# A change to a kernel

A Trainium2 kernel in Tile. Each change is traced through the code before it is run; then its result is given, and at the end why.

## The inputs

From the reference program:

~~~python
kernel_name = 'mk_decoder_postln_d2_seqx_r8_086ed8'
~~~

The reference program's inputs, by name, type and shape:

~~~text
x: float32 [32, 56, 128]
ctx_1024: float32 [32, 1500, 128]
L0_attn_wq: float32 [128, 128]
L0_attn_bq: float32 [128]
L0_attn_wk: float32 [128, 128]
L0_attn_bk: float32 [128]
L0_attn_wv: float32 [128, 128]
L0_attn_bv: float32 [128]
L0_attn_wo: float32 [128, 128]
L0_attn_bo: float32 [128]
L0_xattn_Wk: float32 [128, 128]
L0_xattn_Wv: float32 [128, 128]
L0_xattn_bv: float32 [128]
L0_xattn_Wq: float32 [128, 128]
L0_xattn_bq: float32 [128]
L0_xattn_Wo: float32 [128, 128]
L0_xattn_bo: float32 [128]
L0_ffn_w_up: float32 [8, 512, 128]
L0_ffn_w_down: float32 [8, 128, 512]
L0_ffn_b_up: float32 [8, 512]
L0_ffn_b_down: float32 [8, 128]
L0_ffn_w_router: float32 [8, 128]
L1_attn_ln_g: float32 [128]
L1_attn_ln_b: float32 [128]
L1_attn_mix_w: float32 [128, 1, 3]
L1_attn_mix_b: float32 [128]
L1_attn_Wi: float32 [128, 128]
L1_attn_bi: float32 [128]
L1_attn_Wsin: float32 [128, 32]
L1_attn_bsin: float32 [32]
L1_attn_Wd: float32 [128, 32]
L1_attn_bd: float32 [32]
L1_attn_Wsel: float32 [128, 32]
L1_attn_bsel: float32 [32]
L1_attn_Wso: float32 [32, 128]
L1_attn_bso: float32 [128]
L1_attn_Wg: float32 [128, 128]
L1_attn_bg: float32 [128]
L1_attn_Wout: float32 [128, 128]
L1_attn_bout: float32 [128]
L1_xattn_ln_gamma: float32 [128]
L1_xattn_ln_beta: float32 [128]
L1_xattn_w_q: float32 [128, 1024]
L1_xattn_w_kv: float32 [128, 2048]
L1_xattn_w_out: float32 [1024, 128]
L1_xattn_b_out: float32 [128]
L1_xattn_gate: float32 [1]
L1_ffn_shared_gate: float32 [256, 128]
L1_ffn_shared_up: float32 [256, 128]
L1_ffn_shared_down: float32 [128, 256]
L1_ffn_gate_w: float32 [8, 128, 256]
L1_ffn_up_w: float32 [8, 128, 256]
L1_ffn_down_w: float32 [8, 256, 128]
L1_ffn_router_w: float32 [8, 128]
L1_ffn_routing_bias: float32 [8]
~~~

## The kernel

This version passes the check below. Parts that the changes do not touch are left out, as marked.

~~~python
import math
from contextlib import ExitStack
import concourse.bass as bass
import concourse.tile as tile
from concourse import mybir
from concourse.masks import make_identity
from concourse._compat import with_exitstack
F32 = mybir.dt.float32
AF = mybir.ActivationFunctionType
ALU = mybir.AluOpType
AX = mybir.AxisListType
B, S, D, SK = 32, 56, 128, 1500
TP = 2 * S
NPAIR = B // 2
NJ = 2
G = 2 * NJ
T = NJ * TP
GROUPS = [[0], [1]] + [[p, p + 1] for p in range(2, NPAIR, 2)]
NG = len(GROUPS)
H0, DH0, WIN = 16, 8, 32
H1, DH1 = 16, 64
E = 8
U0, U1 = 512, 256
SD = 32
PK, CK = 125, 12
PSPLIT = 112
NS, CS = 3, 4
EPS = 1e-5
TAIL = 96
NEG = -1.0e30
SQ = [
    "wq0", "wk0", "wv0", "wo0", "xq0", "xk0", "xv0", "xo0", "wi1", "wg1", "wout1",
]
C_SIN = len(SQ) * D
C_DEC = C_SIN + SD
C_SEL = C_DEC + SD
C_R0 = C_SEL + SD
C_R1 = C_R0 + E
N_SQ = C_R1 + E
VEC = [
    "bq0", "bk0", "bv0", "xbq0", "xbv0", "lng1", "lnb1", "mixb1", "mw0", "mw1", "mw2",
    "bi1", "bg1", "bso1", "xg1", "xb1",
]
C_BUP = len(VEC)
N_VEC = C_BUP + E * U0 // D
SVEC = ["bsin1", "bdec1", "bsel1"]
ROW = ["bo0", "xbo0", "bout1", "xbo1"]
C_RB = len(ROW) * D
C_GATE = C_RB + E
N_ROW = C_GATE + 1
CYCLE = 1 / 2400
MATMUL_MIN, TRANSPOSE = 0.23, 0.145
PRE_US, POST_US, PAIR_US = 71.3, 31.0, 78.5
PROJECT_US = 3.6
BLOCKS = ((0, 512), (512, 384))
@with_exitstack
def decoder_kernel(
    ctx: ExitStack,
    tc: tile.TileContext,
    x: bass.AP,
    mem: bass.AP,
    sq_w: bass.AP,
    vecs: bass.AP,
    svecs: bass.AP,
    rows: bass.AP,
    wup0: bass.AP,
    wdn0: bass.AP,
    bdn0: bass.AP,
    wso1: bass.AP,
    heads1: bass.AP,
    shared1: bass.AP,
    gate1: bass.AP,
    up1: bass.AP,
    down1: bass.AP,
    out: bass.AP,
):
    nc = tc.nc
    PSUM = bass.MemoryType.PSUM
    P = 128
    NQ = H1 * S
    const = ctx.enter_context(tc.tile_pool(name="const", bufs=1))
    p_s = ctx.enter_context(tc.tile_pool(name="p_s", bufs=3, space=PSUM))
    p_v = ctx.enter_context(tc.tile_pool(name="p_v", bufs=2, space=PSUM))
    p_t = ctx.enter_context(tc.tile_pool(name="p_t", bufs=1, space=PSUM))
    p_f = ctx.enter_context(tc.tile_pool(name="p_f", bufs=2, space=PSUM))
    dram = ctx.enter_context(tc.tile_pool(name="dram", bufs=1, space=bass.MemoryType.DRAM))
    place = {"aside": None}
    def bank(pool, tag):
        if pool is p_f and place["aside"]:
            pool, tag = p_s, "s"
        return pool.tile([P, 512], F32, tag=tag, name=tag)
    class Aside:
        def __init__(self, parts):
            self.parts = [[t, 0] for t in parts]
            self.slots, self.turn = {}, {}
        def tile(self, shape, tag, bufs):
            n = math.prod(shape[1:])
            if tag not in self.slots:
                self.slots[tag], self.turn[tag] = [], 0
                for _ in range(bufs):
                    part = next(p for p in self.parts if p[1] + n <= p[0].shape[1])
                    self.slots[tag].append(part[0][:, part[1] : part[1] + n])
                    part[1] += n
            t = self.slots[tag][self.turn[tag]]
            self.turn[tag] = (self.turn[tag] + 1) % len(self.slots[tag])
            t = t[: shape[0]]
            if len(shape) == 3:
                t = t.rearrange("p (a b) -> p a b", a=shape[1])
            return t
    class Shelf:
        def __init__(self, name, bufs):
            self.pool, self.bufs = ctx.enter_context(tc.tile_pool(name=name, bufs=bufs)), bufs
        def tile(self, shape, dtype, tag, name, bufs=None):
            if place["aside"]:
                return place["aside"].tile(shape, tag, bufs or self.bufs)
            return self.pool.tile(shape, dtype, tag=tag, name=name, bufs=bufs or self.bufs)
    clock = {"pe": 0.0}
    def mm(ps, lhsT, rhs, start=True, stop=True):
        nc.tensor.matmul(ps, lhsT=lhsT, rhs=rhs, start=start, stop=stop)
        n = math.prod(rhs.shape[1:])
        k, m = lhsT.shape[0], math.prod(lhsT.shape[1:])
        part = 0.5 if k <= 32 else 0.25 if m <= 32 else 0.5 if m <= 64 else 1.0
        clock["pe"] += part * max(4 * n * CYCLE + 0.016, MATMUL_MIN)
    def tr(ps, in_):
        k = in_.shape[0]
        nc.tensor.transpose(ps, in_, ident[:k, :k])
        clock["pe"] += TRANSPOSE
    x_first = [const.tile([TP, D], F32, name=f"x_first{i}") for i in range(2)]
    for i, t in enumerate(x_first):
        nc.scalar.dma_start(t, x[i * TP : (i + 1) * TP, :])
    ident = const.tile([P, P], F32, name="ident")
    make_identity(nc, ident)
    sq = const.tile([P, N_SQ], F32, name="sq")
    vec = const.tile([P, N_VEC], F32, name="vec")
    nc.sync.dma_start(vec, vecs)
    nc.sync.dma_start(sq[:, : 4 * D], sq_w[:, : 4 * D])
    row = const.tile([P, N_ROW], F32, name="row")
    nc.sync.dma_start(row, rows.to_broadcast([P, N_ROW]))
    svec = const.tile([SD, len(SVEC)], F32, name="svec")
    nc.sync.dma_start(svec, svecs)
    wso = const.tile([SD, D], F32, name="wso")
    nc.sync.dma_start(wso, wso1)
    bdn = const.tile([E, D], F32, name="bdn")
    nc.sync.dma_start(bdn, bdn0)
    w_sh = const.tile([P, 3 * U1], F32, name="w_sh")
    m1 = const.tile([P, H1, D], F32, name="m1")
    n1 = const.tile([P, H1, D], F32, name="n1")
    cxN = [const.tile([PK, CK, D + 1], F32, name=f"cxN{i}") for i in range(2)]
    amN = [const.tile([PK, CK, D + 1], F32, name=f"amN{i}") for i in range(2)]
    amT = const.tile([P, CK * PK], F32, name="amT")
    memT = [dram.tile([P, CK * PK], F32, tag=f"memT{b}", name=f"memT{b}") for b in range(B)]
    qo = [const.tile([P, 2, NQ], F32, name=f"qo{i}") for i in range(3)]
    qpad0 = const.tile([P, G, 64], F32, name="qpad")
    nc.gpsimd.memset(qpad0, 0.0)
    hp0 = const.tile([P, G, S + 2], F32, name="hp")
    def load_context(t, b):
        rows_of = mem[b].rearrange("(p c) d -> p c d", p=PK)
        for lo, hi in ((0, PSPLIT), (PSPLIT, PK)):
            nc.sync.dma_start(t[lo:hi, :, :D], rows_of[lo:hi])
    def sqw(name):
        i = SQ.index(name)
        return sq[:, i * D : (i + 1) * D]
    def vcol(name):
        i = VEC.index(name)
        return vec[:, i : i + 1]
    def rowb(name):
        i = ROW.index(name)
        return row[:TP, i * D : (i + 1) * D]
    hmask = const.tile([P, H0], F32, name="hmask")
    nc.gpsimd.memset(hmask, 1.0)
    nc.gpsimd.affine_select(
        out=hmask, in_=hmask, compare_op=ALU.is_ge, fill=0.0, base=0,
        pattern=[[-DH0, H0]], channel_multiplier=1,
    )
    nc.gpsimd.affine_select(
        out=hmask, in_=hmask, compare_op=ALU.is_ge, fill=0.0, base=DH0 - 1,
        pattern=[[DH0, H0]], channel_multiplier=-1,
    )
    hmask4 = const.tile([P, 4], F32, name="hmask4")
    nc.vector.tensor_reduce(hmask4, hmask.rearrange("p (g r) -> p r g", g=4), AX.X, ALU.max)
    vmask = const.tile([TP, 2, 32], F32, name="vmask")
    nc.gpsimd.memset(vmask, 1.0)
    lower = const.tile([TP, 2, 32], F32, name="lower")
    nc.gpsimd.memset(lower, 1.0)
    for t, first in ((vmask, 0), (lower, 1)):
        for base, sign in ((-first * DH0, 1), ((first + 1) * DH0 - 1, -1)):
            nc.gpsimd.affine_select(
                out=t, in_=t, compare_op=ALU.is_ge, fill=0.0, base=base,
                pattern=[[-sign * 2 * DH0, 2], [sign, 32]], channel_multiplier=0,
            )
    for t, base, mult in ((vmask, S - 1, -1), (lower, -S, 1)):
        nc.gpsimd.affine_select(
            out=t, in_=t, compare_op=ALU.is_ge, fill=0.0, base=base,
            pattern=[[0, 2], [0, 32]], channel_multiplier=mult,
        )
    nc.gpsimd.tensor_tensor(vmask, vmask, lower, ALU.add)
    wmask = const.tile([P, S], F32, name="wmask")
    nc.gpsimd.memset(wmask, 0.0)
    for b in range(2):
        for base, step, mult in ((WIN, -1, 1), (WIN, 1, -1)):
            nc.gpsimd.affine_select(
                out=wmask[64 * b : 64 * b + 64], in_=wmask[64 * b : 64 * b + 64],
                compare_op=ALU.is_ge, fill=NEG, base=base,
                pattern=[[step, S]], channel_multiplier=mult,
            )
    eid = const.tile([TP, NJ, E], F32, name="eid")
    eid_far = const.tile([TP, NJ, E], F32, name="eid_far")
    mhalf = const.tile([P, 1], F32, name="mhalf")
    tgate = const.tile([P, 1], F32, name="tgate")
    gbias = const.tile([TP, D], F32, name="gbias")
    hbg = const.tile([P, 1], F32, name="hbg")
    hsv = const.tile([SD, len(SVEC)], F32, name="hsv")
    hwso = const.tile([SD, D], F32, name="hwso")
    def late_constants():
        for t in (*cxN, *amN):
            nc.gpsimd.memset(t[:, :, D : D + 1], 1.0)
        nc.gpsimd.iota(
            eid, pattern=[[0, NJ], [1, E]], base=0, channel_multiplier=0,
            allow_small_or_imprecise_dtypes=True,
        )
        nc.gpsimd.tensor_scalar(eid_far, eid, float(E), None, ALU.add)
        nc.gpsimd.memset(mhalf, -0.5)
        nc.scalar.activation(tgate, row[:, C_GATE : C_GATE + 1], AF.Tanh)
        nc.gpsimd.tensor_scalar(gbias, rowb("xbo1"), tgate[:TP], None, ALU.mult)
        nc.gpsimd.tensor_scalar(hbg, vcol("bg1"), 0.5, None, ALU.mult)
        nc.gpsimd.tensor_scalar(hsv, svec, 0.5, None, ALU.mult)
        nc.gpsimd.tensor_scalar(hwso, wso, 0.5, None, ALU.mult)
        nc.gpsimd.memset(hp0, 0.0)
    def fold_heads(hw):
        for dst, a, b, sc in ((m1, 0, 1, DH1**-0.5), (n1, 2, 3, 1.0)):
            for q in range(2):
                for par in range(2):
                    ps = bank(p_v, "v")
                    r0 = par * DH1
                    for i in range(4):
                        mm(
                            ps[:, i * D : (i + 1) * D],
                            hw[r0 : r0 + DH1, a, 4 * q + i, :],
                            hw[r0 : r0 + DH1, b, 4 * q + i, :],
                        )
                    nc.vector.tensor_scalar_mul(
                        dst[:, 8 * q + par : 8 * q + 8 : 2, :],
                        ps.rearrange("p (h d) -> p h d", h=4), sc,
                    )
                    yield
    sbig = ctx.enter_context(tc.tile_pool(name="sbig", bufs=1))
    mid = Shelf("mid", 1)
    work = Shelf("work", 2)
    tiny = Shelf("tiny", 4)
    wst = ctx.enter_context(tc.tile_pool(name="wst", bufs=2))
    def here(tile, tag):
        return place["aside"].tile(tile.shape, tag, 1) if place["aside"] else tile
    def contexts_0():
        return amN if place["aside"] else cxN
    def wide_tile(tag, n=T, bufs=1):
        return work.tile([P, T], F32, tag=tag, name=tag, bufs=bufs)[:, :n]
    def tok_tile(tag, bufs=2):
        return work.tile([TP, D], F32, tag=tag, name=tag, bufs=bufs)
    def big_tile(i):
        return mid.tile([P, H0 * TP], F32, tag=f"big{i}", name=f"big{i}")
    def hidden_tile():
        return mid.tile([P, U0 // D, T], F32, tag="hT", name="hT", bufs=2)
    def pair(t, j):
        return t[:, j * TP : (j + 1) * TP]
    def linear(lhsT, rhs, n, m=P):
        ps = bank(p_f, "f")
        mm(ps[:m, :n], lhsT, rhs)
        return ps[:m, :n]
    def affine(out, in_, bias, scale=1.0):
        nc.scalar.activation(out, in_, AF.Identity, bias=bias, scale=scale)
    def transposed(tiles):
        ps = bank(p_f, "f")
        for j, t in enumerate(tiles):
            tr(pair(ps, j), t)
        return ps[:, : len(tiles) * TP]
    def to_features(tiles, tag):
        t = wide_tile(tag)[:, : len(tiles) * TP]
        nc.vector.tensor_copy(t, transposed(tiles))
        return t
    def moments(r):
        st = tiny.tile([TP, 6], F32, tag="st", name="st")
        nc.vector.bn_stats(st, r)
        mv = tiny.tile([TP, 2], F32, tag="mv", name="mv", bufs=8)
        nc.vector.bn_aggr(mv, st)
        return mv
    def root(mv, mul, add):
        rs = tiny.tile([TP, 1], F32, tag="rs", name="rs", bufs=8)
        nc.vector.tensor_scalar(rs, mv[:, 1:2], mul, add, ALU.mult, ALU.add)
        nc.gpsimd.tensor_tensor(rs, rs, mhalf[:TP], ALU.pow)
        return rs
    def scaled(r, mv, rs, tag, bufs=2):
        y = tok_tile(tag, bufs)
        nc.vector.tensor_scalar(y, r, mv[:, 0:1], rs, ALU.subtract, ALU.mult)
        return y
    def measure(r):
        mv = moments(r)
        return r, mv, root(mv, 1.0, EPS)
    def normalize(r, tag, bufs=2):
        return scaled(*measure(r), tag, bufs)
    def measure_twice(r):
        mv = moments(r)
        return r, mv, root(mv, 1.0 + EPS, EPS * EPS), root(mv, 1.0, EPS)
    def normalized_twice(ms, tag, bufs=2):
        hs = [scaled(r, mv, rs, "h") for r, mv, rs, _ in ms]
        return [(scaled(r, mv, rs, tag, bufs), h) for (r, mv, _, rs), h in zip(ms, hs)]
    def plus(a, b, tag="r"):
        r = tok_tile(tag)
        nc.vector.tensor_tensor(r, a, b, ALU.add)
        return r
    def ahead(a, b, tag="res", bufs=2):
        r = tok_tile(tag, bufs)
        nc.gpsimd.tensor_tensor(r, a, b, ALU.add)
        return r
    obias = const.tile([TP, D], F32, name="obias")
    made, late = [], []
    def make_obias():
        nc.vector.tensor_tensor(
            obias, linear(vcol("bv0").to_broadcast([P, TP]), sqw("wo0"), D, TP), rowb("bo0"), ALU.add
        )
    HOP, NORM, LOAD = 2.5, 6.0, 14.0
    class Gelu(float):
        pass
    table = {"gelu": True}
    def self_attention(xs):
        nj, nt, nb = len(xs), len(xs) * TP, 2 * len(xs)
        n_s, n_t = H0 * S, H0 // 2 * P
        sa, sta = big_tile(0), big_tile(1)
        xd = sta[:, n_t : n_t + 2 * nt].rearrange("p (b r s) -> p b r s", b=nb, r=2)
        nc.vector.tensor_copy(
            xd,
            transposed(xs).rearrange("p (b s) -> p b s", b=nb)
            .unsqueeze(2).to_broadcast([P, nb, 2, S]),
        )
        xT = xd[:, :, 0, :]
# ... lines 335 to 338 left out
        yield HOP
        qpad = here(qpad0, "qpad")[:, :nb]
        kT, oT = wide_tile("kT0", nt), wide_tile("oT0", nt)
        affine(
            qpad[:, :, :S],
            linear(sqw("wq0"), xT, nt).rearrange("p (b s) -> p b s", b=nb), vcol("bq0"),
        )
        yield 0
# ... lines 347 to 349 left out
        for j in range(nj):
            v = hidden_tile().rearrange("p u t -> p (u t)")[:TP, : 2 * H0 // 2 * 32]
            v = v.rearrange("p (i r f) -> p i r f", i=8, r=2)
            ps = bank(p_f, "f")
            for b in range(2):
                xb = xd[:, 2 * j + b].rearrange("p r s -> p (r s)")
                mm(ps[:TP, b * D : (b + 1) * D], xb, sqw("wv0"))
            nc.vector.tensor_tensor(
                v,
                ps[:TP, : 2 * D].rearrange("p (i f) -> p i f", i=8)
                .unsqueeze(2).to_broadcast([TP, 8, 2, 32]),
                vmask.unsqueeze(1).to_broadcast([TP, 8, 2, 32]),
                ALU.mult,
            )
            kb = mid.tile([P, 4, TP], F32, tag="kb", name="kb", bufs=2)
            kb = kb.rearrange("p r t -> p (r t)").rearrange("p (b r k) -> p b r k", b=2, r=4)
            nc.gpsimd.tensor_tensor(
                kb,
                pair(kT, j).rearrange("p (b k) -> p b k", b=2)
                .unsqueeze(2).to_broadcast([P, 2, 4, S]),
                hmask4.unsqueeze(1).unsqueeze(3).to_broadcast([P, 2, 4, S]),
                ALU.mult,
            )
# ... lines 373 to 379 left out
        for j in range(nj):
            s = sa[:, j * n_s : (j + 1) * n_s]
            s3 = s.rearrange("p (h k) -> p h k", h=H0)
            mx = tiny.tile([P, H0], F32, tag="mx16", name="mx16")
            for q in range(2):
                pss = []
                for i in (2 * q, 2 * q + 1):
                    r = slice(32 * i, 32 * i + 32)
                    ps = bank(p_f, "f")
                    for b in range(2):
                        mm(
# ... lines 391 to 394 left out
                for i, ps in zip((2 * q, 2 * q + 1), pss):
                    nc.vector.scalar_tensor_tensor(
                        s3[:, 4 * i : 4 * i + 4, :],
                        ps[:, :w].rearrange("p (h k) -> p h k", h=4),
                        DH0**-0.5,
                        wmask.unsqueeze(1).to_broadcast([P, 4, S]),
                        ALU.mult, ALU.add,
                    )
                c = slice(8 * q, 8 * q + 8)
                nc.vector.tensor_reduce(mx[:, c], s3[:, c, :], AX.X, ALU.max)
                nc.vector.tensor_tensor(
                    s3[:, c, :], s3[:, c, :],
                    mx[:, c].unsqueeze(2).to_broadcast([P, 8, S]), ALU.subtract,
                )
                nc.scalar.activation(
# ... lines 410 to 413 left out
        for j in range(nj):
# ... lines 415 to 417 left out
            for i in range(2):
                ps = bank(p_f, "f")
                for h in range(4):
                    c = (4 * i + h) * 2 * S
                    tr(ps[:TP, h * P : (h + 1) * P], s[:, c : c + 2 * S])
                nc.scalar.copy(st[:, i * 512 : (i + 1) * 512], ps[:TP])
                yield 0
            yield HOP
            pz = bank(p_f, "f")
            for r in range(2):
                for i in range(4):
# ... lines 429 to 431 left out
                    )
            po = bank(p_f, "f")
            for b in range(2):
                for r in range(2):
# ... lines 436 to 442 left out
            rz = work.tile([P, TP], F32, tag="o0", name="o0", bufs=1)
# ... lines 444 to 457 left out
    def load_x0(pp):
        cxN = contexts_0()
        for i in range(2):
            b = 2 * pp + i
            load_context(cxN[i], b)
    def cross_attention_0(xs, g):
        nj, nt, nb = len(xs), len(xs) * TP, 2 * len(xs)
        cxN, qpad = contexts_0(), here(qpad0, "qpad")[:, :nb]
        xT = to_features(xs, "xT")
        res = [ahead(t, rowb("xbo0")) for t in xs]
# ... lines 468 to 471 left out
        nc.scalar.mul(
            qpad[:, :, :S],
            linear(sqw("xk0"), qp, nt).rearrange("p (b s) -> p b s", b=nb),
            1.0 / math.sqrt(D),
        )
        w = CS * PK
        for p in range(nj):
            cxT = [big_tile(i) for i in range(2)]
            for i in range(2):
                for k in range(NS):
                    ps = bank(p_f, "f")
                    for c in range(CS):
                        tr(ps[:, c * PK : (c + 1) * PK], cxN[i][:, k * CS + c, :D])
                    copy = nc.vector.tensor_copy if k == 1 else nc.scalar.copy
                    copy(cxT[i][:, k * w : (k + 1) * w], ps[:, :w])
                    yield 0
                nc.sync.dma_start(memT[2 * GROUPS[g][p] + i], cxT[i][:, : CK * PK])
            yield 0.4
            pr = cxT[0]
            mx = tiny.tile([P, NS], F32, tag="mx", name="mx")
            for k in range(NS):
                ps = bank(p_f, "f")
                for i in range(2):
                    mm(
                        ps[64 * i : 64 * i + 64, :w], qpad[:, 2 * p + i, :],
                        cxT[i][:, k * w : (k + 1) * w],
                    )
                nc.scalar.copy(pr[:, k * w : (k + 1) * w], ps[:, :w])
                nc.vector.tensor_reduce(
                    mx[:, k : k + 1], pr[:, k * w : (k + 1) * w], AX.X, ALU.max
                )
                yield 0
            nm = tiny.tile([P, 1], F32, tag="nm", name="nm")
            nc.vector.tensor_reduce(nm, mx, AX.X, ALU.max, negate=True)
            for k in range(NS):
                nc.scalar.activation(
                    pr[:, k * w : (k + 1) * w], pr[:, k * w : (k + 1) * w], AF.Exp, bias=nm
                )
            yield 5.0
            pt = cxT[1][:PK, : CK * P].rearrange("p (c q) -> p c q", c=CK)
            for k in range(NS):
                ps = bank(p_f, "f")
                for c in range(CS):
                    lo = (k * CS + c) * PK
                    tr(ps[:PK, c * P : (c + 1) * P], pr[:, lo : lo + PK])
                copy = nc.scalar.copy if k == 1 else nc.vector.tensor_copy
                copy(
                    pt[:, k * CS : (k + 1) * CS, :],
                    ps[:PK].rearrange("p (c q) -> p c q", c=CS),
                )
                yield 0
            yield 0.8
            po = bank(p_f, "f")
            for c in range(CK):
                for i in range(2):
# ... lines 527 to 530 left out
            rz = tiny.tile([P, 1], F32, tag="rz", name="rz")
            nc.vector.reciprocal(rz, po[:, D : D + 1])
            o = work.tile([P, D], F32, tag="ao0", name="ao0")
# ... lines 534 to 538 left out
            yield 2.5
            ps = bank(p_f, "f")
            tr(ps[:, :P], o)
            nc.vector.tensor_copy(
                pair(oT, p).rearrange("p (b s) -> p b s", b=2),
# ... lines 544 to 556 left out
    def top2(lg):
        nj = lg.shape[1]
        def col(tag):
            return tiny.tile([TP, nj], F32, tag=tag, name=tag, bufs=2)
        def all_(tag):
            return tiny.tile([TP, nj, E], F32, tag=tag, name=tag, bufs=2)
        def wide_of(c):
            return c.unsqueeze(2).to_broadcast([TP, nj, E])
        picks = []
        for n in range(2):
# ... lines 567 to 571 left out
            first = col("first")
            nc.vector.tensor_reduce(first, eq, AX.X, ALU.min)
            hot = all_(f"hot{n}")
            nc.vector.tensor_tensor(hot, eid[:, :nj], wide_of(first), ALU.is_equal)
# ... lines 576 to 581 left out
    def mix(picks, weights):
        nj = weights[0].shape[1]
        w = tiny.tile([TP, nj, E], F32, tag="wmix", name="wmix", bufs=2)
        t = tiny.tile([TP, nj, E], F32, tag="wtmp", name="wtmp", bufs=2)
        for dst, (_, hot), p in zip((w, t), picks, weights):
            nc.vector.tensor_tensor(dst, hot, p.unsqueeze(2).to_broadcast([TP, nj, E]), ALU.mult)
        nc.vector.tensor_tensor(w, w, t, ALU.add)
        return w
    def router(xT, c0, nj=NJ):
        ps = bank(p_f, "f")
        for j in range(nj):
            mm(ps[:TP, j * E : (j + 1) * E], pair(xT, j), sq[:, c0 : c0 + E])
        return ps[:TP, : nj * E].rearrange("p (j e) -> p j e", j=nj)
    def down(hT, w, nu, j):
        ps = bank(p_f, "f")
        for u in range(nu):
            mm(
                ps[:TP, :D], pair(hT[:, u, :], j), w[:, u * D : (u + 1) * D],
                start=(u == 0), stop=(u == nu - 1),
            )
        return ps[:TP, :D]
    def experts_0(xs, then=None):
        nj, nt = len(xs), len(xs) * TP
        nu = U0 // D
        def weights(e):
            wu = wst.tile([P, U0], F32, tag="w0", name="wu0", bufs=4)
            nc.sync.dma_start(wu, wup0[:, e * U0 : (e + 1) * U0])
            wd = wst.tile([P, U0], F32, tag="w0", name="wd0", bufs=4)
            nc.sync.dma_start(wd, wdn0[:, e * U0 : (e + 1) * U0])
            return wu, wd
# ... lines 612 to 614 left out
        lg = tiny.tile([TP, nj, E], F32, tag="lg", name="lg", bufs=2)
        nc.vector.tensor_copy(lg, router(xT, C_R0, nj))
        picks = top2(lg)
        p1 = tiny.tile([TP, nj], F32, tag="p1", name="p1", bufs=2)
        p2 = tiny.tile([TP, nj], F32, tag="p2", name="p2", bufs=2)
# ... lines 620 to 626 left out
        for e in range(E + 1):
            last = (ws, hT)
            if e < E:
                if e > 0:
                    ws = nxt
                if e + 1 < E:
                    nxt = weights(e + 1)
                if then and e == 5:
                    then()
                hT = hidden_tile()[:, :, :nt]
                for u0 in range(0, nu, 2):
                    yield Gelu(0)
                    ps = bank(p_f, "f")
                    for k in range(2):
                        u = u0 + k
# ... lines 642 to 648 left out
            if e == 1:
                yield 0
                wT = work.tile([E, T], F32, tag="wT", name="wT", bufs=1)[:, :nt]
                ps = bank(p_f, "f")
                for j in range(nj):
                    tr(pair(ps[:E], j), w[:, j, :])
                nc.vector.tensor_copy(wT, ps[:E, :nt])
                yield HOP
# ... lines 657 to 666 left out
    def recurrent_mixer(both):
        nj, nt, nb = len(both), len(both) * TP, 2 * len(both)
        hp = here(hp0, "hp")[:, :nb]
        res, hs = [], [h for _, h in both]
        for t, _ in both:
# ... lines 672 to 675 left out
        affine(
            hp[:, :, 1 : S + 1], transposed(hs).rearrange("p (b s) -> p b s", b=nb),
            vcol("lnb1"), vcol("lng1"),
        )
        mT = wide_tile("xT", nt)
        m3 = mT.rearrange("p (b s) -> p b s", b=nb)
        nc.vector.tensor_scalar(
            m3, hp[:, :, 0:S], vcol("mw0"), vcol("mixb1"), ALU.mult, ALU.add
# ... lines 684 to 690 left out
        def state_in(c0, scale, bias, i):
            t = small[:, i * nt : (i + 1) * nt]
            nc.scalar.activation(
                t, linear(sq[:, c0 : c0 + SD], mT, nt, SD), AF.Tanh, bias=bias[:, i : i + 1],
                scale=scale,
            )
            return t
# ... lines 698 to 708 left out
        nc.vector.tensor_scalar(dec, dec, 0.5, 0.5, ALU.mult, ALU.add)
        nc.vector.memset(dec.rearrange("p (b s) -> p b s", b=nb)[:, :, 0:1], 0.0)
        sta = xst
        nc.vector.tensor_tensor_scan(sta, dec, new, 0.0, ALU.mult, ALU.add)
# ... lines 713 to 732 left out
    def query_input(both, g):
        nt = len(both) * TP
        aside, place["aside"] = place["aside"], None
        for pp, (t, _) in zip(GROUPS[g], both):
            res1[pp] = ahead(t, gbias, "res1", 4)
        place["aside"] = aside
        hs = [h for _, h in both]
        xT = wide_tile("xT", nt)
        affine(xT, transposed(hs), vcol("xb1"), vcol("xg1"))
        return xT
    def queries_1(xT, g):
        pairs = GROUPS[g]
        nt, nb = len(pairs) * TP, 2 * len(pairs)
        while not projected(pairs[-1] - 3) or not folding.over:
            yield None
        for i in range(H1 // 2):
            ps = bank(p_f, "f")
            for k in range(2):
                mm(ps[:, k * nt : (k + 1) * nt], m1[:, 2 * i + k, :], xT)
            src = ps[:, : 2 * nt].rearrange("p (h b s) -> p b h s", h=2, b=nb)
            for j, pp in enumerate(pairs):
                dst = qo[pp % 3][:, :, 2 * i * S : (2 * i + 2) * S]
                copy = nc.scalar.copy if j else nc.vector.tensor_copy
                copy(
                    dst.rearrange("p b (h s) -> p b h s", h=2),
                    src[:, 2 * j : 2 * j + 2],
# ... lines 759 to 761 left out
    def projected(pp):
        return pp < 0 or pp in done
    def experts_1(xs):
        nu, nj = U1 // D, len(xs)
        n = nj * TP
        def weights(e):
            t = wst.tile([P, 3 * U1], F32, tag="w1", name="w1", bufs=3)
            for i, w in enumerate((gate1, up1, down1)):
                nc.sync.dma_start(t[:, i * U1 : (i + 1) * U1], w[:, e * U1 : (e + 1) * U1])
            return t
        xT = to_features(xs, "pxT")
        yield HOP
        lg = tiny.tile([TP, nj, E], F32, tag="lg", name="lg", bufs=2)
        nc.vector.tensor_tensor(
            lg, router(xT, C_R1, nj),
            row[:TP, C_RB : C_RB + E].unsqueeze(1).to_broadcast([TP, nj, E]), ALU.add,
        )
        nc.scalar.activation(lg, lg, AF.Exp, scale=-1.0)
# ... lines 780 to 782 left out
        p1 = tiny.tile([TP, nj], F32, tag="p1", name="p1", bufs=2)
        p2 = tiny.tile([TP, nj], F32, tag="p2", name="p2", bufs=2)
# ... lines 785 to 793 left out
        for e in range(E + 2):
            last = (ws, hT)
            if e <= E:
# ... lines 797 to 800 left out
                hT = mid.tile([P, nu, T], F32, tag="h1", name="h1", bufs=2)[:, :, :n]
                pg, pu = bank(p_f, "f"), bank(p_f, "f")
                for ps, lo in ((pg, 0), (pu, U1)):
                    for u in range(nu):
                        c = lo + u * D
                        mm(ps[:, u * n : (u + 1) * n], ws[:, c : c + D], xT)
                th = mid.tile([P, nu * T], F32, tag="th", name="th")[:, : nu * n]
# ... lines 808 to 833 left out
    def load_x(g):
        xs = []
        for pp in GROUPS[g]:
            t = tok_tile("xin", 4)
            nc.sync.dma_start(t, x[pp * TP : (pp + 1) * TP, :])
            xs.append(t)
        return xs
    xin = {}
    def behind_experts(acc, g):
        xs = yield from recurrent_mixer(
            normalized_twice([measure_twice(a) for a in acc], "y")
        )
        xT = query_input(xs, g)
        yield HOP
        yield from queries_1(xT, g)
    def pre(g):
        xs = xin.pop(g)
        if g + 1 < NG:
            xin[g + 1] = load_x(g + 1)
        xs = yield from self_attention(xs)
        xs = yield from cross_attention_0(xs, g)
        acc = yield from experts_0(xs)
        yield NORM
        yield from behind_experts(acc, g)
    crossed, early = {}, {}
    def opening(g):
        xs = [x_first[g]]
        load_x0(GROUPS[g][0])
        yield 0
        xs = yield from self_attention(xs)
        crossed[g] = yield from cross_attention_0(xs, g)
        if g == 0:
            while len(crossed) < 2:
                yield None
            early["acc"] = yield from experts_0(
                crossed[0] + crossed[1], lambda: (load_attended_T(0), load_attended(0))
            )
        while "acc" not in early:
            yield None
        yield from behind_experts(early["acc"][g : g + 1], g)
    attended = set()
    def post(k):
        xs, t0 = [], k * T
        for pp in (2 * k, 2 * k + 1):
            while pp not in attended:
                yield None
            yield HOP
            ps = bank(p_f, "f")
            for h in range(H1):
                mm(
                    ps[:, :TP], n1[:, h, :], qo[pp % 3][:, :, h * S : (h + 1) * S],
                    start=(h == 0), stop=(h == H1 - 1),
                )
            yT = work.tile([P, TP], F32, tag="yT", name="yT")
            nc.vector.tensor_copy(yT, ps[:, :TP])
            done.add(pp)
            yield HOP
            ps = bank(p_f, "f")
            tr(ps[:TP, :D], yT)
            r = tok_tile("pr")
            nc.vector.scalar_tensor_tensor(
                r, ps[:TP, :D], tgate[:TP], res1.pop(pp), ALU.mult, ALU.add
            )
            xs.append(normalize(r, "py", 4))
            if pp % 2 == 0 and k + 1 < NPAIR // 2:
                continue
            yield NORM
            for y in (yield from experts_1(xs)):
                nc.sync.dma_start(out[t0 : t0 + TP, :], y)
                t0 += TP
            xs = []
    def attention():
        blocks = [(b, q0, n) for b in range(B) for q0, n in BLOCKS]
        prev = None
        old = None
        tail = []
        for i in range(len(blocks) + 2):
            cur = None
            if i < len(blocks):
                b, q0, n = blocks[i]
                if q0 == 0:
                    if b % 2 == 0 and any(b // 2 == pairs[0] for pairs in GROUPS):
                        yield ("need", b // 2)
                s = sbig.tile([P, CK, n], F32, tag=f"s{n}", name=f"s{n}")[:PK]
                m4 = mid.tile([P, 2, 512], F32, tag="m", name="m")[:, :, :n]
                nc.gpsimd.memset(m4[TAIL:, 0, :], NEG)
                m = m4[:PK]
                qT = qo[(b // 2) % 3][:, b % 2, q0 : q0 + n]
                cur = (b, q0, n, s)
                for c in range(CK):
                    ps = bank(p_s, "s")
                    mm(ps[:PK, :n], amT[:, c * PK : (c + 1) * PK], qT)
                    nc.scalar.copy(s[:, c, :], ps[:PK, :n])
                    if c % 2 == 1 and 1 < c < CK - 2:
                        a = s[:, 0:2, :] if c == 3 else m
                        nc.vector.tensor_tensor(m, a, s[:, c - 1 : c + 1, :], ALU.max)
                        if c == CK - 3:
                            nc.vector.tensor_tensor(m[:, 0, :], m[:, 0, :], m[:, 1, :], ALU.max)
                    elif c >= CK - 2:
                        nc.vector.tensor_tensor(m[:, 0, :], m[:, 0, :], s[:, c, :], ALU.max)
                    if c % 2 == 0 and tail:
                        tail.pop(0)()
                    if not tail:
                        table["gelu"] = True
                    if c == 5 and old is not None:
                        outputs(old)
                        old = None
                    if c % 2:
                        yield 0
                if q0 and b + 1 < B:
                    load_attended_T(b + 1)
            elif old is not None:
                outputs(old)
                old = None
            for f in tail:
                f()
            tail = []
            if cur:
                nm = maxima(cur, m4)
            os = []
            nt = prev[2] // P if prev else 0
            for t in range(max(nt, 2)):
                if t < nt:
                    po = values(prev, t)
                    for k in range(3):
                        next(po)
                        if t == 1 and k == 2 and cur:
                            table["gelu"] = False
                            nb = spread(cur, nm)
                            tail = probabilities(cur, nb)
                            for f in tail[:1]:
                                f()
                            tail = tail[1:]
                        yield 0
                    os.append(next(po))
                elif t == 1 and cur:
                    yield 2.0
                    nb = spread(cur, nm)
                    tail = probabilities(cur, nb)
                if t >= 2 and tail:
                    tail.pop(0)()
            if prev:
                old = (prev, os)
            if cur and cur[1] == 0 and cur[0] + 1 < B:
                load_attended(cur[0] + 1)
            prev = cur
    def load_attended(b):
        load_context(amN[b % 2], b)
    def load_attended_T(b):
        nc.sync.dma_start(amT, memT[b])
    def maxima(blk, m):
        n = blk[2]
        nc.vector.transpose(
            m[:, 1, :].rearrange("p (g i) -> p g i", i=32),
            m[:, 0, :].rearrange("p (g j) -> p g j", j=32),
        )
        up = tiny.tile([P, 16], F32, tag="up", name="up", bufs=2)[:, : n // 32]
        nc.vector.tensor_reduce(
            up, m[:, 1, :].rearrange("p (g i) -> p g i", i=32), AX.X, ALU.max, negate=True
        )
        two = tiny.tile([64, 16], F32, tag="two", name="two", bufs=2)[:, : n // 32]
        nc.vector.tensor_tensor(two, up[:64], up[64:], ALU.min)
        nm = tiny.tile([P, 4], F32, tag="nm1", name="nm1", bufs=2)
        for r in range(4):
            nc.vector.tensor_tensor(
                nm[32 * r : 32 * r + 32, : n // P], two[:32, r::4], two[32:, r::4], ALU.min
            )
        return nm
    def spread(blk, nm):
        n = blk[2]
        ps = bank(p_t, "t")
        for t in range(n // P):
            tr(ps[:PK, t * P : (t + 1) * P], nm[:, t : t + 1].to_broadcast([P, PK]))
        nb = mid.tile([PK, 512], F32, tag="nb", name="nb")[:, :n]
        nc.scalar.copy(nb, ps[:PK, :n])
        return nb
    def probabilities(blk, nb):
        _, _, n, s = blk
        def part(k):
            c = s[:, 3 * k : 3 * k + 3, :]
            nc.vector.tensor_tensor(
                c, c, nb.unsqueeze(1).to_broadcast([PK, 3, n]), ALU.add
            )
            nc.scalar.activation(c, c, AF.Exp)
        return [lambda k=k: part(k) for k in range(4)]
    def values(blk, t):
        b, _, _, s = blk
        po = bank(p_v, "v")
        for c in range(CK):
            mm(
                po[:, : D + 1], s[:, c, t * P : (t + 1) * P], amN[b % 2][:, c, :],
                start=(c == 0), stop=(c == CK - 1),
            )
            if c % 4 == 3:
                yield
        rz = tiny.tile([P, 1], F32, tag="rz1", name="rz1")
        nc.vector.reciprocal(rz, po[:, D : D + 1])
        o = work.tile([P, D], F32, tag="ao", name="ao", bufs=5)
        nc.scalar.activation(o, po[:, :D], AF.Copy, scale=rz)
        yield o
    def outputs(old):
        (b, q0, n, _), os = old
        ps = bank(p_t, "t")
        for t, o in enumerate(os):
            tr(ps[:, t * P : (t + 1) * P], o)
        nc.vector.tensor_copy(qo[(b // 2) % 3][:, b % 2, q0 : q0 + n], ps[:, :n])
        if q0 and b % 2:
            attended.add(b // 2)
    class Thread:
        def __init__(self, gen, aside=None):
            self.gen, self.spent, self.at, self.over = gen, 0.0, 0.0, False
            self.aside, self.gelu = aside, False
        def step(self):
            t0 = clock["pe"]
            place["aside"] = self.aside
            try:
                lat = next(self.gen)
            except StopIteration:
                lat, self.over = 0, True
            place["aside"] = None
            self.spent += clock["pe"] - t0
            self.at = clock["pe"] + (lat or 0)
            self.gelu = isinstance(lat, Gelu)
            return lat is not None
        def drain(self, *others):
            while not self.over:
                if not self.step():
                    for o in others:
                        if not o.over:
                            o.step()
    flat = sbig.tile([P, CK, 512], F32, tag="s512", name="s512")
    flat = flat.rearrange("p c n -> p (c n)")
    room = sbig.tile([P, CK, 384], F32, tag="s384", name="s384")
    n_hw = 4 * H1 // 2 * D
    hw = flat[:, :n_hw].rearrange("p (a i d) -> p a i d", a=4, i=H1 // 2)
    spare = mid.tile([P, 2, 512], F32, tag="m", name="m")
    folding = Thread(fold_heads(hw))
    aside = Aside([
        spare.rearrange("p c n -> p (c n)"), qo[2].rearrange("p b n -> p (b n)"),
        flat[:, n_hw:], room.rearrange("p c n -> p (c n)"),
    ])
    for lo, hi in ((4 * D, 8 * D), (8 * D, N_SQ)):
        nc.sync.dma_start(sq[:, lo:hi], sq_w[:, lo:hi])
    leader, follower = Thread(opening(0)), Thread(opening(1), aside)
    leader.step()
    follower.step()
    nc.sync.dma_start(hw, heads1)
    nc.sync.dma_start(w_sh, shared1)
    place["aside"] = aside
    nc.gpsimd.memset(here(qpad0, "qpad"), 0.0)
    nc.gpsimd.memset(here(hp0, "hp"), 0.0)
    place["aside"] = None
    n = 0
    while not (leader.over and follower.over):
        for t, at in ((leader, 0), (folding, 0), (follower, 6)):
            if n >= at and not t.over and (t is not folding or "acc" in early):
                t.step()
        n += 1
    load_x0(GROUPS[2][0])
    xin[2] = load_x(2)
    pres = [Thread(pre(g)) for g in range(NG)]
    posts = [Thread(post(k)) for k in range(NPAIR // 2)]
    pres[0].over = pres[1].over = True
    main = Thread(attention())
    def until(th, us):
        while not th.over and th.at <= clock["pe"] and th.spent < us:
            if th.gelu and not table["gelu"] and th.spent > us - 5.0:
                break
            if not th.step():
                break
    def finish(th):
        while not th.over:
            if not th.step():
                for i, o in enumerate([o for o in posts if not o.over][:2]):
                    if i == 0 or o.spent < PROJECT_US:
                        o.step()
    while not main.over:
        c0, got = clock["pe"], None
        try:
            got = next(main.gen)
        except StopIteration:
            main.over = True
        main.spent += clock["pe"] - c0
        if got and isinstance(got, tuple):
            for g, pairs in enumerate(GROUPS):
                if pairs[0] <= got[1]:
# ... lines 1120 to 1128 left out
        if k is not None:
# ... lines 1130 to 1132 left out
            until(posts[k], due)
            if k + 1 < len(posts) and at >= 2 * k + 3:
                until(posts[k + 1], PROJECT_US)
    for th in posts:
# ... lines 1137 to 1141 left out
    def units(w):
        e, u, d = w.shape
        return w.reshape(e, u // D, D, d).transpose(2, 0, 1, 3).reshape(D, -1)
    def heads(w):
        return w.reshape(H1 // 2, 2 * DH1, D).transpose(1, 0, 2)
# ... lines 1147 to 1201 left out
def kernel(**inputs):
# ... lines 1203 to 1206 left out
    for name, a in _packed(inputs).items():
        arrays[f"in_{name}_dram"] = a
        args.append(nc.dram_tensor(f"in_{name}_dram", a.shape, F32, kind="ExternalInput").ap())
    args.append(nc.dram_tensor("out_0_dram", (B * S, D), F32, kind="ExternalOutput").ap())
# ... lines 1211 to 1215 left out
~~~

## The check

Each version is built for the chip and then run in the instruction-level simulator with its race detector on. The run must end, and the outputs must be finite and agree with the reference within bounds. A version can fail by a data race, a semaphore race, a deadlock, NaN or inf, wrong values, a read of memory that it has not written, or a refusal by the build. The simulator fills memory that was never written with NaN and refuses most reads of bytes that still belong to an earlier tile. Tile gives a tile its slot at its first write; tiles of one tag take their slots in the order in which the code first writes them, while other ready work may be reordered; a deadlock over slots is found when the kernel is built.

## Change 1, to the kernel above

~~~diff
--- before.py
+++ after.py
@@ -26,6 +26,7 @@
 PSPLIT = 112
 NS, CS = 3, 4
 EPS = 1e-5
+STORE_AT, SPREAD_AT, FIRST_AT = (0, 1), (1, 1), (2, 0)
 TAIL = 96
 NEG = -1.0e30
 SQ = [
@@ -211,6 +212,7 @@
     hbg = const.tile([P, 1], F32, name="hbg")
     hsv = const.tile([SD, len(SVEC)], F32, name="hsv")
     hwso = const.tile([SD, D], F32, name="hwso")
+    one = const.tile([32, 32], F32, name="one")
     def late_constants():
         for t in (*cxN, *amN):
             nc.gpsimd.memset(t[:, :, D : D + 1], 1.0)
@@ -220,6 +222,7 @@
         )
         nc.gpsimd.tensor_scalar(eid_far, eid, float(E), None, ALU.add)
         nc.gpsimd.memset(mhalf, -0.5)
+        nc.gpsimd.memset(one, 0.0)
         nc.scalar.activation(tgate, row[:, C_GATE : C_GATE + 1], AF.Tanh)
         nc.gpsimd.tensor_scalar(gbias, rowb("xbo1"), tgate[:TP], None, ALU.mult)
         nc.gpsimd.tensor_scalar(hbg, vcol("bg1"), 0.5, None, ALU.mult)
@@ -957,9 +960,12 @@
                     po = values(prev, t)
                     for k in range(3):
                         next(po)
-                        if t == 1 and k == 2 and cur:
+                        if cur and (t, k) == STORE_AT:
+                            nm = store_maxima(cur, nm)
+                        if cur and (t, k) == SPREAD_AT:
+                            nb = spread(cur, nm)
+                        if cur and (t, k) == FIRST_AT:
                             table["gelu"] = False
-                            nb = spread(cur, nm)
                             tail = probabilities(cur, nb)
                             for f in tail[:1]:
                                 f()
@@ -968,7 +974,7 @@
                     os.append(next(po))
                 elif t == 1 and cur:
                     yield 2.0
-                    nb = spread(cur, nm)
+                    nb = spread(cur, store_maxima(cur, nm))
                     tail = probabilities(cur, nb)
                 if t >= 2 and tail:
                     tail.pop(0)()
@@ -993,19 +999,21 @@
         )
         two = tiny.tile([64, 16], F32, tag="two", name="two", bufs=2)[:, : n // 32]
         nc.vector.tensor_tensor(two, up[:64], up[64:], ALU.min)
-        nm = tiny.tile([P, 4], F32, tag="nm1", name="nm1", bufs=2)
-        for r in range(4):
-            nc.vector.tensor_tensor(
-                nm[32 * r : 32 * r + 32, : n // P], two[:32, r::4], two[32:, r::4], ALU.min
-            )
-        return nm
-    def spread(blk, nm):
+        nc.vector.tensor_tensor(one[:, : n // 32], two[:32], two[32:], ALU.min)
+        line = tiny.tile([32, 32], F32, tag="line", name="line", bufs=2)
+        nc.vector.transpose(line, one)
+        return line
+    def store_maxima(blk, line):
         n = blk[2]
-        ps = bank(p_t, "t")
-        for t in range(n // P):
-            tr(ps[:PK, t * P : (t + 1) * P], nm[:, t : t + 1].to_broadcast([P, PK]))
+        md = dram.tile([16, 32], F32, tag="md", name="md", bufs=4)[: n // 32]
+        nc.scalar.dma_start(md, line[: n // 32])
+        return md
+    def spread(blk, md):
+        n = blk[2]
         nb = mid.tile([PK, 512], F32, tag="nb", name="nb")[:, :n]
-        nc.scalar.copy(nb, ps[:PK, :n])
+        nc.scalar.dma_start(
+            nb, md.rearrange("a b -> (a b)").unsqueeze(0).to_broadcast([PK, n])
+        )
         return nb
     def probabilities(blk, nb):
         _, _, n, s = blk
~~~

### Trace

1. The hunks in order.
- Constants `STORE_AT, SPREAD_AT, FIRST_AT = (0, 1), (1, 1), (2, 0)`: points (t, k) of the `values` loop.
- New SBUF tile `one`, [32, 32] fp32, pool `const`.
- `late_constants` gains `nc.gpsimd.memset(one, 0.0)`.
- `attention`: `store_maxima` at (0, 1), `spread` at (1, 1), `probabilities` and the first part at (2, 0).
- The branch for no `prev` calls `spread(cur, store_maxima(cur, nm))`.
- `maxima` writes `one[:, : n // 32]` and transposes it into `line` (tag "line", bufs 2). Tag "nm1" goes.
- `store_maxima` DMAs `line` to DRAM tile `md` (tag "md", bufs 4). `spread` DMAs `md` broadcast into `nb`. The `p_t` bank, PE transposes and the ScalarE copy of `spread` go.

2. Is the layout the same? Take n = 512. `nc.vector.transpose` works on 32×32 blocks, so `up[32a + j, g]` is minus the maximum of query 32g + j over the keys in quadrant a, g = 0..15. `two` folds 128 partitions to 64. The new `min` folds to `one[j, g]`, the negated maximum of query 32g + j. Then `line[g, j] = one[j, g]`, `md[g, j]` flattens by "(a b)" to index 32g + j, and `nb[p, q]` is the value of query q on all 125 partitions. The old code gave `nm[32r + j, t]` = group 4t + r, query 128t + 32r + j, the same value. For n = 384: g = 0..11, `md[:12]` is 384 contiguous elements, and `nb[:, :384]` matches.

3. Who writes `one` before `nc.vector.transpose(line, one)` reads all 32 columns? The `min` writes columns 0..15 (n = 512) or 0..11 (n = 384). Columns 16..31 are written only by the memset in `late_constants`. The call of `late_constants` is not printed; it lies in left-out lines. What the printed lines show: the same function writes the ones column of `cxN` and `amN`, `eid`, `mhalf` and `hp0`. `root` reads `mhalf` and `top2` reads `eid` in the `opening` threads, and `while not (leader.over and follower.over)` ends before `main = Thread(attention())` steps. So the function is traced before the first `maxima`. If it were traced again later, it would zero `one` between two `maxima` calls, and each call rewrites its columns before the transpose with no yield between. For n = 384, columns 12..15 hold the previous block's finite values and land in `line` rows 12..15, which `line[: n // 32]` leaves out.

4. Is `one` safe as a single buffer? Block i+1's `min` overwrites it after block i's transpose read it. Both are VectorE accesses of one tile, and Tile tracks read-after-write and write-after-read per tile, also against the GpSimd memset. `one` is a `const` tile with its own name and one slot.

5. Are the operands legal? `tensor_tensor(one[...], two[:32], two[32:], min)` has inputs starting in quadrants 0 and 1. The Trainium skill, "VectorE: DVE Perf Modes", warns that such an instruction can hang with a later unheld one and that the compiler back end refuses differing start partitions. The removed loop had `two[:32, r::4], two[32:, r::4]`, the same start partitions, and `up[:64], up[64:]` stays, so this build path has shown that it accepts the form. For the hang: the next VectorE instruction is the transpose, which reads `one` and so waits on the `min`; Tile also makes later instructions at risk wait. The transpose is [32, 32] SBUF to SBUF, one block. The DMAs are fp32 to fp32 from the ACT queue, no cast, no PSUM. The source of the second repeats by a zero step; the Trainium skill, "DMA: Bandwidth & Descriptors", allows a repeating source and forbids only a repeating destination. The destination has 125 partitions, so k is 5 (largest divisor ≤ 16), which costs speed; 125 rows of 2 KiB are far below 65,535 descriptors per engine.

6. Are all three points reached? `nt = prev[2] // P` is 4 or 3.
- i = 0: `prev` None, nt = 0, `range(2)`; t = 1 takes the `elif`, store, spread and `tail` of 4 parts. At i = 1 the loop pops at c = 0, 2, 4, 6.
- i = 1: prev n = 512, nt = 4. Store at (0, 1), spread at (1, 1), at (2, 0) part 0 runs and 3 remain; `if t >= 2 and tail` pops at t = 2 and t = 3; 1 is left for c = 0 of i = 2.
- i = 2: prev n = 384, nt = 3. t = 2 exists, so (2, 0) is met; one pop, 2 left.
- i = 63, the last `cur`: nt = 4, 1 left. At i = 64 `for f in tail: f()` runs it before `values(prev, 0)`.
- i = 64, 65: `cur` None, all three `if cur` tests fail.
`for f in tail` precedes every `values` call, so all four parts of `prev` are traced before its `s` is read. `nm` is `line` until (0, 1) and `md` afterwards, and `if cur: nm = maxima(cur, m4)` rebinds it each trip.

7. Store then load of `md`: a race? Both DMAs sit on the ACT queue, and the same DMA page warns that one queue does not order a read behind an earlier write; only the completion semaphore does. `md` comes from `dram.tile`, so Tile records the write `dma_start(md, line[...])` and the read through `md.rearrange(...)` on the same tile and emits the wait, as it must for `memT` between store and `load_attended_T`. The view covers exactly the rows written, [0, n/32).

8. `nb` has one slot. Block i+1's load must wait for part 3 of block i, whose VectorE add was traced in the score loop or flush of trip i+1, before `spread`. ScalarE's sequencer may stall on that wait. Does the add need anything behind it on ScalarE? It needs `s` and `nb` of block i, both traced earlier. The `line` slot (2 bufs) is released by its store, traced in the same trip. Every wait points backwards in trace order, so no cycle forms.

9. Removed waits. The transposes' wait on `nm`, the `p_t` slot wait and the copy's PSUM read go. `outputs` is now the sole printed user of `p_t` tag "t", one allocation per block, released by its `tensor_copy`. `table["gelu"] = False` moves later and only paces the threads; activation table loads are placed by the compiler. `place["aside"]` is None while `main.gen` runs, so `tiny.tile` and `mid.tile` use their pools.

10. Space. `one` adds 128 B per partition and `line` 2 × 128 B, against "nm1" removed at 2 × 32 B: about 320 B more. The total cannot be formed with parts left out.

11. Weighing. No fault followed from the printed lines. The riskiest new access is the broadcast load of `md` behind its store, closed by `md = dram.tile(...)` making both accesses tracked; next is the read of `one` columns 16..31, closed by `nc.gpsimd.memset(one, 0.0)`. What remains open is a build refusal for space or for the broadcast form. The version is expected to pass.

Verdict before the run: it passes the check (chance of passing: 82 in 100).

### Result

The version passed the check.

## Why change 1 passed

A near version read memory that it had not written, or went out of bounds:

~~~text
RuntimeError: Attempt to read data for sbuf tensor one_1293 (id: 157) accessed memory that's partially uninitialized
~~~

From that version to this one:

~~~diff
--- before.py
+++ after.py
@@ -213,4 +213,5 @@
     hsv = const.tile([SD, len(SVEC)], F32, name="hsv")
     hwso = const.tile([SD, D], F32, name="hwso")
+    one = const.tile([32, 32], F32, name="one")
     def late_constants():
         for t in (*cxN, *amN):
@@ -222,4 +223,5 @@
         nc.gpsimd.tensor_scalar(eid_far, eid, float(E), None, ALU.add)
         nc.gpsimd.memset(mhalf, -0.5)
+        nc.gpsimd.memset(one, 0.0)
         nc.scalar.activation(tgate, row[:, C_GATE : C_GATE + 1], AF.Tanh)
         nc.gpsimd.tensor_scalar(gbias, rowb("xbo1"), tgate[:TP], None, ALU.mult)
@@ -998,5 +1000,4 @@
         two = tiny.tile([64, 16], F32, tag="two", name="two", bufs=2)[:, : n // 32]
         nc.vector.tensor_tensor(two, up[:64], up[64:], ALU.min)
-        one = tiny.tile([32, 32], F32, tag="one", name="one", bufs=2)
         nc.vector.tensor_tensor(one[:, : n // 32], two[:32], two[32:], ALU.min)
         line = tiny.tile([32, 32], F32, tag="line", name="line", bufs=2)
~~~

The change holds because the tile `one` is fully written before it is read whole. In `maxima`, `nc.vector.tensor_tensor(one[:, : n // 32], two[:32], two[32:], ALU.min)` writes 16 columns for n = 512 and 12 for n = 384, while `nc.vector.transpose(line, one)` reads all 32. The rule is the simulator's, seen in the message: a VectorE transpose may not read bytes that its tile never had written, even if the results are dropped later by `line[: n // 32]`.

The near version took `one` from `tiny.tile([32, 32], F32, tag="one", name="one", bufs=2)` on every call, with no memset. On the first block, columns 16..31 were unwritten. The message names `one_1293` as "partially uninitialized"; the reader is the transpose: in that version `one` is local to `maxima`, and `nc.vector.transpose(line, one)` is the only instruction there that reads it.

This version makes `one` a single `const` tile and adds `nc.gpsimd.memset(one, 0.0)` in `late_constants`. Columns 16..31 stay 0.0. For n = 384, columns 12..15 hold the last 512-block's values under the same tile, which is a legal read, and they land in rows of `line` that are not stored.

The store and broadcast load of `md` are ordered by Tile's tracking of the `dram.tile`; the race detector raised nothing. On a chip: not run.

The trace in hindsight. The forecast was right. Step 3 decided it: it counted the columns of `one` left unwritten by the `min` and closed them with the memset, the line the near version lacked. Step 3 rested on the unprinted call of `late_constants`. Step 5 closed the start-partition rule on the removed loop using the same form, against the skill page on VectorE, which says the compiler back end refuses it; the build accepted it. Step 10 rested on slot sizes without a total. The pass settles space, the broadcast DMA form and the ordering on `md` for the build and simulator, not the quadrant hang on a chip.

To carry over. When a new scratch tile is written on `n // 32` columns but read whole by a 32×32 `nc.vector.transpose`, check who writes the remaining columns under that same tile. A tile taken afresh from a pool on each call has no such writer unless the call itself writes the rest; a persistent tile with one memset does.
